# A change to a kernel

A Trainium2 kernel in raw Bass. Each change is traced through the code before it is run; then its result is given, and at the end why.

## The inputs

From the reference program:

~~~python
kernel_name = 'mk_macaron_d1_jaxref_r8_cd50b3'
~~~

The reference program's inputs, by name, type and shape:

~~~text
L0_attn_x: float32 [8, 512, 128]
L0_attn_time_mix_k: float32 [1, 1, 128]
L0_attn_time_mix_v: float32 [1, 1, 128]
L0_attn_time_mix_r: float32 [1, 1, 128]
L0_attn_time_decay: float32 [128]
L0_attn_time_first: float32 [128]
L0_attn_Wk: float32 [128, 128]
L0_attn_Wv: float32 [128, 128]
L0_attn_Wr: float32 [128, 128]
L0_attn_Wo: float32 [128, 128]
L0_ffn_gate_w: float32 [128, 8]
L0_ffn_w1: float32 [8, 128, 512]
L0_ffn_w3: float32 [8, 128, 512]
L0_ffn_w2: float32 [8, 512, 128]
~~~

## The kernel

This version passes the check below. Parts that the changes do not touch are left out, as marked.

~~~python
from collections import Counter, namedtuple
from contextlib import ExitStack
import concourse.bass as bass
from concourse import mybir
ALU = mybir.AluOpType
ACT = mybir.ActivationFunctionType
AX = mybir.AxisListType
F32 = mybir.dt.float32
F16 = mybir.dt.float16
BF16 = mybir.dt.bfloat16
I32 = mybir.dt.int32
U8 = mybir.dt.uint8
P = 128
B, S, D = 8, 512, 128
# ... lines 15 to 21 stand in the diff
RUNS = len(UNITS)
SET = tuple(r % R1 for r in range(RUNS))
SETS = max(SET) + 1
U0 = tuple(sum(UNITS[r // R1 * R1:r]) for r in range(RUNS))
UG = max(UNITS)
JG = UG * JU
T = 128
STEPS = tuple((u * S * TOPK + E * (T - 1)) // T for u in UNITS)
SINGLES = E + 1
PAIRS = tuple((n - SINGLES) // 2 for n in STEPS)
NQ = tuple(n + SINGLES for n in PAIRS)
ROWS = tuple(max(STEPS[g::R1]) * T for g in range(SETS))
START = tuple(sum(STEPS[:r]) for r in range(RUNS + 1))
# ... lines 35 to 37 left out
UPW, DNW = 4 * F // 2, FC * D
WORDS = UPW + DNW
EPS = 1e-5
WS = 64.0
# ... lines 42 to 48 left out
RING = 6
# ... lines 50 to 53 left out
MIX = [("combine", 0), ("mstats", 1), ("mrsqrt", 1), ("mnorm", 2), ("hi_m", 2), ("lo_m", 2), ("turn_m", 4),
       ("xT", 4), ("pk", 5), ("k", 5), ("pv", 5), ("v", 5), ("peak", 5), ("pr", 6), ("r", 6), ("gaps", 6),
       ("exps", 7), ("exps2", 7), ("sum_a", 8), ("sum_b", 9), ("weigh", 9), ("divide", 10), ("divide2", 11),
       ("att", 11), ("out", 13), ("add", 13)]
CHOOSE = [("pick", 0), ("pick2", 0), ("count", 2), ("place", 2), ("place2", 2), ("scatter", 2), ("tiles", 3),
          ("weights", 3)]
FINISH = [("combine", 0), ("write", 3)]
MIX_DONE = [step for step, _ in MIX].index("att") + 1
HOLDS = [("turn", "A", "xnT"), ("turn_m", "A", "xT"), ("pv", "A", "v"), ("out", "A", "add"), ("count", "A", "place2"),
# ... lines 63 to 71 stand in the diff
ROOM = {"dve": 2.1, "act": 1.8}
RATE = 1.6
EARLY = -1
LEAD = 2
Chain = namedtuple("Chain", "steps run unit start follows done")
def make_plan():
    chains = []
    def chain(steps, run, b, first, follows=()):
        chains.append(Chain(steps, run, b, first, list(follows), []))
# ... lines 81 to 86 left out
    for run in range(2, R1):
        route(run, [chain(NORM, run, b, 0) for b in range(UNITS[run])])
    for g in range(R1):
        for b in range(UNITS[g]):
            mixed[U0[g] + b] = gathered[g, b] = chain(MIX, g, b, 10 ** 6)
        for run in range(R1, RUNS):
            if U0[run] + UNITS[run] in range(U0[g] + 1, U0[g] + UNITS[g] + 1):
                route(run, [chain(NORM, run, b, 0, [mixed[U0[run] + b]]) for b in range(UNITS[run])])
    for run in range(R1, RUNS - 1):
# ... lines 96 to 110 stand in the diff
                for c in range(TOPK)]
        waiting.append((due, ready, name, run, b, many))
    held, load, room = {}, Counter(), 0
    left = {run: UNITS[run] * JU * TOPK for run in range(1, RUNS)}
    clock, tile, entered = -1, -1, -1
    while tile < TILES - 1 or any(len(c.done) < len(c.steps) for c in chains):
        clock += 1
        if tile < TILES - 1 and not any(tile + 1 > START[run] - LEAD and left[run] for run in left):
            tile += 1
        wanted = set()
        for eng in ROOM:
            load[eng] = max(0, load[eng] - ROOM[eng])
        for run in range(RUNS - 1):
# ... lines 124 to 129 left out
        while room >= 1 and any(w[1] <= clock for w in waiting):
            first = min(w for w in waiting if w[1] <= clock)
            _, _, name, run, b, many = first
# ... lines 133 to 135 left out
            if not many:
                waiting.remove(first)
# ... lines 138 to 140 left out
        for k, (steps, run, b, start, follows, done) in enumerate(chains):
            lane = [c for c in chains[:k] if c.steps is steps]
            while len(done) < len(steps):
                step, at = steps[len(done)]
                due = done[-1] + at - steps[len(done) - 1][1] if done else start
                takes = [what for name, what, _ in HOLDS if name == step]
                frees = [what for _, what, name in HOLDS if name == step]
                if (clock < due or any(len(c.done) <= len(done) for c in lane[-1:])
                        or any(len(c.done) < len(c.steps) or c.done[-1] >= clock for c in follows)):
                    break
                if wanted & set(takes):
                    break
                if any(held.get(what) is not None for what in takes if what not in frees):
                    wanted.update(takes)
                    break
# ... lines 156 to 162 stand in the diff
                for what in takes:
                    held[what] = k
                for eng in COST:
                    load[eng] += COST[eng].get(step, 0)
                done.append(clock)
                plan.append((tile, step, run, b))
                if step == "scatter":
                    ask(clock + 1, START[run] - 3, "scatter", run, 0)
    last = [(TILES, step, RUNS - 1, b) for step in ("gather", "combine", "write") for b in range(UNITS[-1])]
# ... lines 172 to 179 left out
    run = run_of(t)
# ... lines 181 to 184 left out
TILE_OF = [tile_of(t) for t in range(TILES)]
FIRST_STEP = [next(t for t in range(TILES) if TILE_OF[t][0] == q) for q in range(QSTART[RUNS])]
def last_step(q):
    return FIRST_STEP[q] + TILE_OF[FIRST_STEP[q]][2] - 1
def wait(eng, sem, value):
    if not isinstance(value, int) or value > 0:
        eng.wait_ge(sem, value)
def in_order(tile, step, before_tiles=None):
    for _, name, run, b in (p for p in PLAN if p[0] == EARLY):
        step(name, run, b)
    if before_tiles:
        before_tiles()
    for t in range(TILES):
        tile(t)
        for _, name, run, b in (p for p in PLAN if p[0] == t):
            step(name, run, b)
def last_steps(step):
    for _, name, run, b in (p for p in PLAN if p[0] == TILES):
        step(name, run, b)
def macaron_kernel(nc, x, channel_vecs, att_w, gate, w1, w3, w2, out):
    with ExitStack() as ctx:
        def sb(name, shape, dt=F32):
            return ctx.enter_context(nc.sbuf_tensor(name, shape, dt))
        def ps(name, shape, dt=F32):
            return ctx.enter_context(nc.psum_tensor(name, shape, dt))
        def sem(name):
            return ctx.enter_context(nc.semaphore(name))
        rows_in = [nc.dram_tensor(f"rows_in{g}", (ROWS[g], 2 * D), F16, kind="Internal").ap() for g in range(SETS)]
# ... lines 213 to 216 left out
        gate_w = sb("gate_w", [P, E])
        att_raw = sb("att_raw", [P, 4, D])
        qkv_f = sb("qkv_f", [P, 6, D])
        qkv_w = sb("qkv_w", [P, 6, 2, D], F16)
        vecs = sb("vecs", [P, 5])
# ... lines 222 to 226 left out
        upper = sb("upper", [P, P], BF16)
        ones16 = sb("ones16", [P, P], BF16)
        zrow = sb("zrow", [P, 2 * D], F16)
        e_desc = sb("e_desc", [P, JG, E])
        t_iota = sb("t_iota", [P, max(PAIRS + (SINGLES,)), E])
        stats = sb("stats", [P, JU, 6])
        mv = sb("mv", [P, B, JU, 2])
        var = sb("var", [P, B, JU])
        bits = sb("bits", [P, B, JU], I32)
        rstd = sb("rstd", [P, B, JU])
        shift = sb("shift", [P, B, JU])
        nwt = sb("nwt", [P, B, JU])
        xn = sb("xn", [P, XSLOTS, JU, D])
# ... lines 240 to 258 stand in the diff
        eid = sb("eid", [P, QSTART[RUNS]], I32)
        rin = sb("rin", [P, SLOTS, 2, 2 * D], F16)
        rT = sb("rT", [P, 2, 2, 2 * T], F16)
        sil = sb("sil", [P, 2, FC * T])
        h = sb("h", [P, RING, FC * T])
        yrow = sb("yrow", [P, YSLOTS, D])
        yg = sb("yg", [P, UG, TOPK, JU, D])
# ... lines 266 to 269 left out
        stage_w = shared[:].rearrange("p (a k f) -> p a k f", a=2, k=E)
        used = [0]
        def part(cols):
            used[0] += cols
            return shared[:, used[0] - cols:used[0]]
        pp, aa, bb = (part(S + 1) for _ in range(3))
        dd, mn, e1, kv, num, den, tm, att = (part(S) for _ in range(8))
        mxx, e2 = (part(2 * S).rearrange("p (a s) -> p a s", a=2) for _ in range(2))
        pa = [ps(f"pa{q}", [P, FC * T]) for q in range(2)]
        pb = [ps(f"pb{q}", [P, FC * T]) for q in range(2)]
        pT = ps("pT", [P, 2, 2 * T], F16)
        py = ps("py", [P, D])
# ... lines 282 to 288 stand in the diff
        s_fill = [sem(f"rows_zeroed{g}") for g in range(SETS)]
        s_const = sem("const_made")
        s_uphi = sem("up_hi_made")
        s_uplo = sem("up_lo_made")
        s_qf = sem("qkv_folded")
        s_qhi = sem("qkv_hi_made")
        s_qlo = sem("qkv_lo_made")
        s_wexp = sem("decay_exp_made")
# ... lines 297 to 301 left out
        s_afull = sem("bankA_full")
        s_aread = sem("bankA_read")
        s_bfull = sem("bankB_full")
        s_bread = sem("bankB_read")
# ... lines 306 to 309 left out
        s_scat = [sem(f"scattered{g}") for g in range(SETS)]
# ... lines 311 to 327 left out
        up_w = ffn_w[:, :, 0:UPW].bitcast(F16).rearrange("p e (a f) -> p e a f", a=4)
        block = ctx.enter_context(nc.Block())
        A_STEPS = ("turn", "turn_m", "pv", "out", "count")
        B_STEPS = ("logits", "pk", "pr", "count")
        NORMS = ("norm", "mnorm")
# ... lines 333 to 339 left out
        @block.sync
        def _(sp):
            xv = x.rearrange("b (j p) d -> p (b j) d", p=P)
            ov = out.rearrange("b (j p) d -> p (b j) d", p=P)
# ... lines 344 to 370 stand in the diff
                if t == START[run]:
                    sp.wait_ge(s_scat[SET[run]], 16 * TOPK * JU * sum(UNITS[SET[run]:run + 1:R1]))
                wait(sp, s_turn, q - SLOTS + 1)
                at = (t - START[run]) * T
                sp.dma_start(rin[:, q % SLOTS, 0:n, :],
                             rows_in[SET[run]][at:at + n * T, :].rearrange("(n p) c -> p n c", p=P)
                             ).then_inc(s_rin[q % SLOTS], 16)
            def store(t):
                run = run_of(t)
                at = (t - START[run]) * T
                sp.wait_ge(s_yrow, t + 1)
                sp.dma_start(rows_out[SET[run]][at:at + T, :], yrow[:, t % YSLOTS, :]
                             ).then_inc(s_yst[t % YSLOTS], 16)
            def step(name, run, b):
                if name == "write":
                    u, js = units(run, b)
                    sp.wait_ge(s_comb, count(("combine",), ("combine", run, b)))
                    sp.dma_start(ov[:, js, :], xres[:, js, :]).then_inc(s_out, 16)
# ... lines 389 to 398 left out
            sp.wait_ge(s_out, 16 * B)
        @block.gpsimd
        def _(pool):
            pool.memset(ident[:], 0.0).then_inc(s_const, 1)
            pool.memset(upper[:], 0.0).then_inc(s_const, 1)
# ... lines 404 to 410 left out
            pool.iota(e_desc[:], [[0, JG], [-1, E]], E, 0, allow_small_or_imprecise_dtypes=True).then_inc(s_const, 1)
            pool.iota(t_iota[:], [[1, max(PAIRS + (SINGLES,))], [0, E]], 0, 0, allow_small_or_imprecise_dtypes=True).then_inc(s_const, 1)
            def scatter(run, b, j, c):
                g = SET[run]
                at = (U0[run] + b) * JU + j
# ... lines 416 to 423 stand in the diff
            def gather(run, b, j, c):
                at = (U0[run] + b) * JU + j
                if (b, j, c) == (0, 0, 0):
                    for k in range(YSLOTS):
                        pool.wait_ge(s_yst[k], 16 * len(range(k, START[run + 1], YSLOTS)))
                if (j, c) == (0, 0):
                    before = [p[1:] for p in PLAN if p[1] == "gather" and p[3] == b]
                    at_b = before.index(("gather", run, b))
                    if at_b:
                        pool.wait_ge(s_comb, count(("combine",), ("combine", before[at_b - 1][1], b)))
                pool.indirect_dma_start(
                    yg[:, b, c, j, :], None, rows_out[SET[run]][0:STEPS[run] * T, :],
                    bass.IndirectOffsetOnAxis(ap=slot[:, c, at:at + 1], axis=0)).then_inc(s_gat[b], 16)
            def every(run, units):
                return [(run, b, j, c) for b in units for j in range(JU) for c in range(TOPK)]
            for one in every(0, range(UNITS[0])):
                scatter(*one)
            for gate, name, *one in TRANSFERS:
                wait(pool, s_h, gate)
                if name == "scatter":
                    scatter(*one)
                else:
                    gather(*one)
            for one in every(RUNS - 1, range(UNITS[-1])):
# ... lines 448 to 459 stand in the diff
                n = TILE_OF[FIRST_STEP[q]][2] * T
                act.wait_ge(s_turn, q + 1)
                if q >= 2:
                    act.wait_ge(s_up3, last_step(q - 2) + 1)
                act.activation(rT[:, q % 2, :, 0:n], pT[:, :, 0:n], ACT.Copy).then_inc(s_rT, 1)
            def copy_y(t):
                act.wait_ge(s_y, t + 1)
                wait(act, s_yst[t % YSLOTS], 16 * (t // YSLOTS))
                act.activation(yrow[:, t % YSLOTS, :], py[:], ACT.Copy).then_inc(s_yrow, 1)
            def tile(t):
                if t + 1 < TILES and TILE_OF[t + 1][1] == 0:
                    copy_T(TILE_OF[t + 1][0])
                act.wait_ge(s_up1, t + 1)
                act.activation(sil[:, t % 2, :], pa[t % 2][:], ACT.Silu, scale=1.0 / WS).then_inc(s_sil, 1)
                if t >= SKEW:
                    copy_y(t - SKEW)
            def normalise(name, run, b):
                u, js = units(run, b)
                i, at = count(NORMS, (name, run, b)), xn_slot(name, run, b)
                scale = "mrsqrt" if name == "mnorm" else "rsqrt"
                act.wait_ge(s_rstd, count(RSQRTS, (scale, run, 0 if (scale, run < 2) == ("rsqrt", True) else b)))
                if i > XSLOTS:
                    order = [p[1:] for p in PLAN if p[1] in NORMS]
                    old, orun, ob = order[i - XSLOTS - 1]
                    act.wait_ge(s_lo, count(("lo", "lo_m"), ("lo" if old == "norm" else "lo_m", orun, ob)))
                    if old == "norm":
                        act.wait_ge(s_afull, count(A_STEPS, ("turn", orun, ob)))
                for j in range(JU):
                    ins = act.activation(xn[:, at, j, :], xres[:, js, :][:, j, :], ACT.Identity,
                                         bias=shift[:, u, j:j + 1], scale=rstd[:, u, j:j + 1])
                ins.then_inc(s_xn, 1)
# ... lines 491 to 496 stand in the diff
                    src = ("norm" if name == "hi" else "mnorm", run, b)
                    act.wait_ge(s_xn, count(NORMS, src))
                    act.activation(parts[:, js, 0:D], xn[:, xn_slot(*src), :, :], ACT.Copy).then_inc(s_hi, 1)
                if name == "xnT":
                    act.wait_ge(s_afull, count(A_STEPS, ("turn", run, b)))
                    wait(act, s_bfull, count(("xnT",), me) and last_logits(run, b))
                    act.activation(xnT[:], bkA[:], ACT.Copy).then_inc(s_aread, 1)
                if name == "keep":
                    act.wait_ge(s_bfull, count(B_STEPS, ("logits", run, b)))
                    wait(act, s_chosen, run)
                    act.activation(logit[:, b * JU:(b + 1) * JU, :],
                                   bkB[:, 0:JU * E].rearrange("p (j e) -> p j e", e=E), ACT.Copy).then_inc(s_bread, 1)
                if name == "count":
                    act.wait_ge(s_chosen, run + 1)
                    jg = JU * UNITS[run]
                    act.activation(ed[:, 0, 0:jg], ed[:, 1, 0:jg], ACT.Tanh, scale=0.5).then_inc(s_ed, 1)
                if name == "xT":
                    act.wait_ge(s_afull, count(A_STEPS, ("turn_m", run, b)))
                    act.activation(xT[:, u % 2, :, 2:S + 2], bkA[:].bitcast(F16).rearrange("p (h s) -> p h s", h=2),
                                   ACT.Copy).then_inc(s_aread, 1)
                if name == "k":
                    act.wait_ge(s_bfull, count(B_STEPS, ("pk", run, b)))
                    wait(act, s_att, count(("att",), ("att", run, b)) - 2)
                    act.activation(kk[:, u % 2, :], bkB[:], ACT.Copy, scale=1.0 / WS).then_inc(s_bread, 1)
                if name == "v":
                    act.wait_ge(s_afull, count(A_STEPS, ("pv", run, b)))
                    act.activation(vv[:, u % 2, :], bkA[:], ACT.Copy, scale=0.5 / WS).then_inc(s_aread, 1)
                if name == "r":
                    act.wait_ge(s_bfull, count(B_STEPS, ("pr", run, b)))
                    act.activation(tr[:, u % 2, :], bkB[:], ACT.Tanh, scale=0.5 / WS).then_inc(s_bread, 1)
# ... lines 527 to 529 left out
                    act.activation(e1, mn, ACT.Exp)
                if name == "exps2":
                    act.activation(e2[:], mxx[:], ACT.Exp, scale=-1.0).then_inc(s_exp, 1)
            def last_logits(run, b):
# ... lines 534 to 540 stand in the diff
        def _(dve):
            chained = [0]
            def link(ins):
                chained[0] += 1
                ins.then_inc(s_chain, 1)
                dve.wait_ge(s_chain, chained[0])
# ... lines 547 to 552 stand in the diff
            def statistics(run, b):
                u, js = units(run, b)
                for j in range(JU):
                    ins = dve.bn_stats(stats[:, j, :], xres[:, js, :][:, j, :])
                link(ins)
                for j in range(JU):
                    ins = dve.bn_aggr(mv[:, u, j, :], stats[:, j, :])
# ... lines 560 to 572 stand in the diff
                u, js = units(run, b)
                src = ("norm" if name == "lo" else "mnorm", run, b)
                dve.wait_ge(s_xn, count(NORMS, src))
                dve.wait_ge(s_hi, count(("hi", "hi_m"), (SPLITS[src[0]], run, b)))
                dve.tensor_tensor(parts[:, js, D:2 * D], xn[:, xn_slot(*src), :, :], parts[:, js, 0:D],
# ... lines 578 to 584 stand in the diff
                    dve.wait_ge(s_const, 7)
                    dve.wait_ge(s_bread, max(count(B_STEPS, ("logits", run, b)) for b in range(UNITS[run])))
                src = masked if c else lg
                link(dve.tensor_reduce(mx[c][:, 0:jg], src, AX.X, ALU.max))
                link(dve.tensor_tensor(first, src, per_token(mx[c]), ALU.is_equal))
                link(dve.tensor_tensor(first, first, e_desc[:, 0:jg, :], ALU.mult))
                link(dve.tensor_reduce(kx[:, 0:jg], first, AX.X, ALU.max))
                link(dve.tensor_tensor(picked, e_desc[:, 0:jg, :], per_token(kx), ALU.is_equal))
                if c == 0:
                    link(dve.scalar_tensor_tensor(masked, picked, -BIG, lg, ALU.mult, ALU.add))
# ... lines 595 to 652 stand in the diff
                                  ALU.mult).then_inc(s_eid, 1)
            def expert_weights(run):
                jg = JU * UNITS[run]
                js = slice(U0[run] * JU, U0[run] * JU + jg)
                dve.wait_ge(s_ed, run + 1)
# ... lines 658 to 666 stand in the diff
                dve.tensor_scalar(wfull[:], wfull[:], wdec[:, 0:1], None, ALU.add)
                for i in range(3):
# ... lines 669 to 682 stand in the diff
                                         ALU.mult, ALU.subtract).then_inc(s_qlo, 1)
            def tile(t):
                dve.wait_ge(s_sil, t + 1)
                dve.wait_ge(s_up3, t + 1)
                if t >= RING:
                    dve.wait_ge(s_y, last_step(TILE_OF[t - RING][0]) + 1)
                dve.tensor_tensor(h[:, t % RING, :], sil[:, t % 2, :], pb[t % 2][:], ALU.mult).then_inc(s_h, 1)
            def combine(run, b):
                u, js = units(run, b)
                runs = [p[2] for p in PLAN if p[1] == "gather" and p[3] == b]
                dve.wait_ge(s_gat[b], 16 * TOPK * JU * (runs.index(run) + 1))
                for c in range(TOPK):
                    for j in range(JU):
                        xj = xres[:, js, :][:, j, :]
                        ins = dve.scalar_tensor_tensor(xj, yg[:, b, c, j, :], wts[:, c, u * JU + j:u * JU + j + 1],
                                                       xj, ALU.mult, ALU.add)
                    if c == 0:
                        link(ins)
                ins.then_inc(s_comb, 1)
                dve.wait_ge(s_comb, count(("combine",), ("combine", run, b)))
# ... lines 703 to 708 stand in the diff
                    if name == "stats" and run < R1:
                        dve.wait_ge(s_x[run], 16)
                    statistics(run, b)
                if name in ("rsqrt", "mrsqrt"):
                    rsqrt(slice(u, u + (UNITS[run] if name == "rsqrt" and run < 2 else 1)))
                if name in ("lo", "lo_m"):
                    parts_lo(name, run, b)
                if name == "pick":
# ... lines 717 to 723 left out
                if name == "tiles":
# ... lines 725 to 727 left out
                if name == "peak":
                    dve.wait_ge(s_bread, count(B_STEPS, ("pk", run, b)))
                    link(dve.tensor_tensor_scan(pp[:, 1:], wfull[:], k, NEG, ALU.add, ALU.max))
                    link(dve.scalar_tensor_tensor(dd, pp[:, 0:S], vecs[:, 4:5], k, ALU.subtract, ALU.subtract))
                if name == "gaps":
# ... lines 733 to 735 left out
                    dve.tensor_scalar(mxx[:, 1, :], dd, wdec[:, 1:2], 0.0, ALU.add, ALU.max).then_inc(s_min, 1)
                if name == "sum_a":
                    dve.wait_ge(s_exp, count(("exps2",), ("exps2", run, b)))
                    dve.wait_ge(s_aread, count(A_STEPS, ("pv", run, b)))
# ... lines 740 to 744 left out
                if name == "weigh":
                    dve.tensor_tensor(num, num, aa[:, 0:S], ALU.add)
                    dve.tensor_tensor(den, bb[:, 0:S], e2[:, 0, :], ALU.add).then_inc(s_sums, 1)
                    dve.wait_ge(s_sums, count(("weigh",), ("weigh", run, b)))
                if name == "divide":
                    dve.wait_ge(s_bread, count(B_STEPS, ("pr", run, b)))
# ... lines 751 to 754 left out
                if name == "att":
                    link(dve.reciprocal(tm[:, 3 * S // 4:], den[:, 3 * S // 4:]))
                    dve.tensor_tensor(att, num, tm, ALU.mult).then_inc(s_att, 1)
                if name == "add":
                    u, js = units(run, b)
                    at = count(A_STEPS, ("out", run, b))
                    dve.wait_ge(s_afull, at)
# ... lines 762 to 768 stand in the diff
            pe.wait_ge(s_const, 7)
            weight_bytes = ffn_w[:].rearrange("p e w -> p (e w)").bitcast(U8)
            def turn_tile(q):
                pe.wait_ge(s_rin[q % SLOTS], 16 * (q // SLOTS + 1))
                wait(pe, s_rT, q)
                for n in range(TILE_OF[FIRST_STEP[q]][2]):
                    for part in range(2):
                        mm = pe.transpose(pT[:, part, n * T:(n + 1) * T],
                                          rin[:, q % SLOTS, n, part * D:(part + 1) * D], ident16[:])
                mm.then_inc(s_turn, 1)
            def up(t, bank, w):
                q, half, n = TILE_OF[t]
                cols = n * T
                for i in range(FC // n):
                    c = half * (FC // n) + i
                    for k, (wp, xp) in enumerate(((0, 0), (0, 1), (1, 0))):
                        at = 2 * ((w + wp) * F + c * P)
                        mm = pe.matmul(bank[:, i * cols:(i + 1) * cols],
# ... lines 787 to 789 left out
            def down(t):
                q, block, n = TILE_OF[t]
                cols, per = n * T, FC // n
                wait(pe, s_yrow, t)
                for c in range(FC):
                    w = weight_bytes[:, bass.ds(experts[q] * 4 + 4 * (UPW + c * D), 4 * D)].bitcast(F32)
                    at = c % per * cols + block * T
                    mm = pe.matmul(py[:], h[:, (FIRST_STEP[q] + c // per) % RING, at:at + T], w, start=(c == 0),
                                   stop=(c == FC - 1))
                mm.then_inc(s_y, 1)
            experts = {}
            def load_experts(run):
                pe.wait_ge(s_eid, run + 1)
                _, found = nc.values_load_multi_w_load_instructions(
# ... lines 804 to 808 left out
            def tile(t):
                q, half, _ = TILE_OF[t]
                if t in START:
                    load_experts(run_of(t))
                if half == 0:
                    pe.wait_ge(s_rT, q + 1)
                wait(pe, s_h, t - 1)
                up(t, pa[t % 2], 0).then_inc(s_up1, 1)
                if t + 1 < TILES and TILE_OF[t + 1][1] == 0:
                    turn_tile(TILE_OF[t + 1][0])
                up(t, pb[t % 2], 2).then_inc(s_up3, 1)
                if t >= SKEW:
                    down(t - SKEW)
            def bank_free(s_read, uses):
                wait(pe, s_read, uses - 1)
            def project(u, i, bank):
                n = 0
                for f, start in ((i, 2), (3 + i, 1)):
                    for wp, xp in ((0, 0), (0, 1), (1, 0)):
                        mm = pe.matmul(bank[:], qkv_w[:, f, wp, :], xT[:, u % 2, xp, start:start + S],
# ... lines 829 to 831 left out
            def step(name, run, b):
                u, js = units(run, b)
                me = (name, run, b)
                if name in A_STEPS:
                    bank_free(s_aread, count(A_STEPS, me))
                if name in B_STEPS:
                    bank_free(s_bread, count(B_STEPS, me))
                if name == "turn":
                    pe.wait_ge(s_xn, count(NORMS, ("norm", run, b)))
                    for j in range(JU):
# ... lines 842 to 848 stand in the diff
                                       start=True, stop=True)
# ... lines 850 to 859 stand in the diff
                    for part in range(2):
                        for j in range(JU):
                            mm = pe.transpose(a16[:, part * S + j * P:part * S + (j + 1) * P],
                                              parts[:, u * JU + j, part * D:(part + 1) * D], ident16[:])
                    mm.then_inc(s_afull, 1)
                if name == "pk":
                    pe.wait_ge(s_qlo, 1)
                    pe.wait_ge(s_aread, count(A_STEPS, ("turn_m", run, b)))
                    project(u, 0, bkB).then_inc(s_bfull, 1)
                if name == "pv":
                    project(u, 1, bkA).then_inc(s_afull, 1)
                if name == "pr":
                    project(u, 2, bkB).then_inc(s_bfull, 1)
                if name == "out":
                    pe.wait_ge(s_att, count(("att",), ("att", run, b)))
                    for j in range(JU):
                        mm = pe.matmul(bkA[:, j * P:(j + 1) * P], att[:, j * P:(j + 1) * P], att_raw[:, 3, :],
                                       start=True, stop=True)
                    mm.then_inc(s_afull, 1)
            def weights_in():
                turn_tile(0)
                pe.wait_ge(s_uplo, E)
# ... lines 882 to 910 left out
~~~

## The check

Each version is built for the chip and then run in the instruction-level simulator with its race detector on. The run must end, and the outputs must be finite and agree with the reference within bounds. A version can fail by a data race, a semaphore race, a deadlock, NaN or inf, wrong values, a read of memory that it has not written, or a refusal by the build. The simulator fills memory that was never written with NaN and refuses most reads of bytes that still belong to an earlier tile. The race detector takes semaphore waits and drains, with what follows from them, as order. Queue order serves between TensorE's matmuls and transposes, except in the row-tile case below; on another engine it does not order a compute instruction's write after an earlier compute instruction's read, whatever the distance. It also counts as data races, when nothing orders them, two engines on one PSUM bank and 32-partition quadrant, reads included; two matmuls from different row tiles of one tiling mode into one bank and quadrant; and two Pool instructions in which different Q7 cores both read or both write the same 16 partitions, the cores being counted from each operand's start partition. A wait on an engine's compute instruction covers its earlier compute instructions. Most reads of SBUF or PSUM bytes last written under another tensor's name are refused, padding included.

## Change 1, to the kernel above

~~~diff
--- before.py
+++ after.py
@@ -15,7 +15,7 @@
 E, F, TOPK = 8, 512, 2
 FC = F // P
 JU = S // P
-FIRST = (2, 2, 2, 2)
+FIRST = (1, 2, 3, 2)
 SECOND = (3, 3, 2)
 UNITS = FIRST + SECOND
 R1 = len(FIRST)
@@ -63,9 +63,9 @@
          ("logits", "B", "keep"), ("pk", "B", "k"), ("pr", "B", "r"), ("count", "B", "place"),
          ("norm", "xn", "lo"), ("mnorm", "xn", "lo_m"), ("xnT", "xnT", "keep"), ("pick", "routing", "weights"),
          ("peak", "gaps", "exps2"), ("exps", "exps", "weigh"), ("sum_a", "sums", "att")]
-COST = {"dve": {"combine": 2.8, "stats": 1.7, "mstats": 1.7, "rsqrt": 2.5, "mrsqrt": 2.5, "lo": 0.7, "lo_m": 0.7,
+COST = {"dve": {"combine": 2.8, "stats": 1.7, "mstats": 1.7, "rsqrt": 2.3, "mrsqrt": 2.3, "lo": 0.7, "lo_m": 0.7,
                 "peak": 2.0, "gaps": 1.4, "sum_a": 1.9, "sum_b": 1.9, "weigh": 1.4, "divide": 1.6, "divide2": 1.8,
-                "att": 1.6, "add": 0.7, "pick": 1.6, "pick2": 1.8, "place": 4.0, "place2": 2.4, "tiles": 1.1,
+                "att": 1.6, "add": 0.7, "pick": 1.6, "pick2": 1.8, "place": 2.5, "place2": 1.6, "tiles": 1.1,
                 "weights": 0.3},
         "act": {"norm": 1.9, "mnorm": 1.9, "hi": 0.6, "hi_m": 0.6, "xnT": 0.6, "keep": 0.2, "xT": 1.0, "k": 0.6,
                 "v": 0.6, "r": 0.6, "exps": 1.9, "exps2": 2.3, "count": 0.2}}
@@ -96,15 +96,20 @@
         for b in range(UNITS[run]):
             gathered[run, b] = chain(FINISH, run, b, 10 ** 6)
     plan, early, one = [], range(UNITS[0]), range(UNITS[1])
-    plan += [(EARLY, "stats", 0, b) for b in early] + [(EARLY, "rsqrt", 0, 0)]
+    for b in early:
+        plan += [(EARLY, "stats", 0, b)]
+    plan += [(EARLY, "split", 0, 0), (EARLY, "rsqrt", 0, 0)]
     plan += [(EARLY, step, 0, b) for b in early for step in ("norm", "hi")]
-    plan += [(EARLY, "stats", 1, b) for b in one]
-    plan += [(EARLY, step, 0, b) for b in early for step in ("lo", "turn", "xnT", "logits", "keep")]
-    plan += [(EARLY, "rsqrt", 1, 0)]
-    plan += [(EARLY, step, 0, 0) for step, _ in CHOOSE[:2]]
-    plan += [(EARLY, "norm", 1, b) for b in one]
-    plan += [(EARLY, step, 0, 0) for step, _ in CHOOSE[2:]]
-    plan += [(EARLY, step, 1, b) for b in one for step in ("hi", "lo")]
+    plan += [(EARLY, "split", 0, 1)]
+    plan += [(EARLY, "lo", 0, b) for b in early]
+    for b in early:
+        plan += [(EARLY, step, 0, b) for step in ("turn", "xnT", "logits")]
+        plan += [(EARLY, "split", 0, 2 + e) for e in range(2) if b == UNITS[0] - 1]
+        plan += [(EARLY, "keep", 0, b)]
+    plan += [(EARLY, step, 0, 0) for step, _ in CHOOSE]
+    plan += [(EARLY, "stats", 1, b) for b in one] + [(EARLY, "split", 0, 4), (EARLY, "rsqrt", 1, 0)]
+    plan += [(EARLY, "split", 0, e) for e in range(5, E)]
+    plan += [(EARLY, step, 1, b) for b in one for step in ("norm", "hi", "lo")]
     transfers, waiting = [], []
     def ask(ready, due, name, run, b):
         many = [(u, j, c) for u in ([b] if name == "gather" else range(UNITS[run])) for j in range(JU)
@@ -156,7 +161,7 @@
                 if (step == "xT" and any(c.done and len(c.done) < MIX_DONE for c in lane[:-1])
                         or step == "keep" and any(len(c.done) < 2 or c.done[1] >= clock for c in chains
                                                   if c.steps is CHOOSE and c.run < run)
-                        or any(step in COST[eng] and load[eng] >= ROOM[eng] for eng in COST)):
+                        or run != 1 and any(step in COST[eng] and load[eng] >= ROOM[eng] for eng in COST)):
                     break
                 for what in frees:
                     held[what] = None
@@ -240,19 +245,21 @@
         parts = sb("parts", [P, B * JU, 2 * D], F16)
         xnT = sb("xnT", [P, S])
         logit = sb("logit", [P, JG, E])
-        rt = [sb(f"rt{i}", [P, JG, E]) for i in range(3)]
-        pick = [sb(f"pick{i}", [P, JG, E]) for i in range(2)]
+        rt = [sb(f"rt{i}", [P, JG, E]) for i in range(2)]
+        picks = sb("picks", [P, TOPK, JG, E])
+        placed = sb("placed", [P, TOPK, JG, E])
         mx = [sb(f"mx{i}", [P, JG]) for i in range(2)]
         kx = sb("kx", [P, JG])
         chosen = sb("chosen", [P, JG, E], BF16)
-        cnt = sb("cnt", [P, E * JG])
-        run_s = sb("run_s", [P, E * JG])
-        one_s = sb("one_s", [P, E * JG])
-        ne = sb("ne", [P, 12, E])
+        one_s = sb("one_s", [P, E])
         nei = sb("nei", [P, 3, E], I32)
+        kp = sb("kp", [P, 2, E])
+        pc = sb("pc", [P, 1 + E])
+        sc = sb("sc", [P, 1 + E])
+        ne = sb("ne", [P, 5, E])
         tcmp = sb("tcmp", [P, max(NQ), E])
         teid = sb("teid", [P, max(NQ)])
-        slotf = sb("slotf", [P, 2, JG])
+        slotf = sb("slotf", [P, TOPK, JG])
         slot = sb("slot", [P, 2, B * JU], I32)
         wts = sb("wts", [P, 2, B * JU])
         ed = sb("ed", [P, 2, JG])
@@ -282,7 +289,9 @@
         bkA = ps("bkA", [P, S])
         bkB = ps("bkB", [P, S])
         s_x = [sem(f"x_in{g}") for g in range(R1)]
-        s_small = sem("small_in")
+        s_gate = sem("gate_in")
+        s_vecs = sem("vecs_in")
+        s_attw = sem("att_w_in")
         s_stage = [sem(f"stage_in{i}") for i in range(E)]
         s_w2 = sem("w2_in")
         s_zrow = sem("zrow_made")
@@ -344,27 +353,33 @@
             def load_x(g):
                 js = slice(U0[g] * JU, (U0[g] + UNITS[g]) * JU)
                 sp.dma_start(xres[:, js, :], xv[:, js, :]).then_inc(s_x[g], 16)
-            def fill(g):
-                sp.dma_start(rows_in[g].rearrange("(p r) c -> p r c", p=P),
-                             zrow[:, None, :].to_broadcast([P, ROWS[g] // P, 2 * D])).then_inc(s_fill[g], 16)
-            load_x(0)
-            sp.dma_start(gate_w[:], gate).then_inc(s_small, 16)
-            sp.dma_start(vecs[:], channel_vecs).then_inc(s_small, 16)
-            load_x(1)
-            sp.wait_ge(s_zrow, 1)
-            fill(0)
-            for e in range(E):
+            def fill(g, start, end):
+                rows = rows_in[g][start:end, :].rearrange("(r p) c -> p r c", p=P)
+                sp.dma_start(rows, zrow[:, None, :].to_broadcast([P, (end - start) // P, 2 * D])).then_inc(s_fill[g], 16)
+            def stage(e):
                 for n, a in enumerate((w1, w3)):
                     sp.dma_start(stage_w[:, n, e, :], a[e, :, :]).then_inc(s_stage[e], 16)
-                if e == 1:
-                    sp.dma_start(att_raw[:], att_w).then_inc(s_small, 16)
+            load_x(0)
+            sp.dma_start(gate_w[:], gate).then_inc(s_gate, 16)
+            sp.dma_start(vecs[:], channel_vecs).then_inc(s_vecs, 16)
+            stage(0)
+            stage(1)
+            load_x(1)
+            for e in range(2, E):
+                stage(e)
+            sp.wait_ge(s_zrow, 1)
+            fill(0, 0, STEPS[0] * T)
+            sp.dma_start(att_raw[:], att_w).then_inc(s_attw, 16)
             for e in range(E):
                 sp.dma_start(ffn_w[:, e, UPW:WORDS].rearrange("p (c d) -> p c d", d=D),
                              w2[e, :, :].rearrange("(c p) d -> p c d", p=P)).then_inc(s_w2, 16)
             for g in range(1, R1):
-                fill(g)
+                fill(g, 0, STEPS[g] * T)
                 if g > 1:
                     load_x(g)
+            for g in range(SETS):
+                if ROWS[g] > STEPS[g] * T:
+                    fill(g, STEPS[g] * T, ROWS[g])
             def load(q):
                 t = FIRST_STEP[q]
                 run, n = run_of(t), TILE_OF[t][2]
@@ -416,8 +431,7 @@
                 if (b, j, c) == (0, 0, 0):
                     pool.wait_ge(s_slots, run + 1)
                     pool.wait_ge(s_lo, max(count(("lo", "lo_m"), ("lo", run, i)) for i in range(UNITS[run])))
-                    if run < R1:
-                        pool.wait_ge(s_fill[g], 16)
+                    pool.wait_ge(s_fill[g], 16 if run < R1 or ROWS[g] == STEPS[g] * T else 32)
                 pool.indirect_dma_start(
                     rows_in[g][:], bass.IndirectOffsetOnAxis(ap=slot[:, c, at:at + 1], axis=0),
                     parts[:, at, :], None).then_inc(s_scat[g], 16)
@@ -448,12 +462,12 @@
                 gather(*one)
         @block.scalar
         def _(act):
-            act.wait_ge(s_small, 16 * 3)
+            act.wait_ge(s_vecs, 16)
             act.activation(wdec[:, 0:1], vecs[:, 3:4], ACT.Exp).then_inc(s_wexp, 1)
-            def split_weights():
-                for e in range(E):
-                    act.wait_ge(s_stage[e], 32)
-                    act.activation(up_w[:, e, 0::2, :], stage_w[:, :, e, :], ACT.Copy, scale=WS).then_inc(s_uphi, 1)
+            def split(e):
+                act.wait_ge(s_stage[e], 32)
+                act.activation(up_w[:, e, 0::2, :], stage_w[:, :, e, :], ACT.Copy, scale=WS).then_inc(s_uphi, 1)
+            def split_mix():
                 act.wait_ge(s_qf, 1)
                 act.activation(qkv_w[:, :, 0, :], qkv_f[:], ACT.Copy, scale=WS).then_inc(s_qhi, 1)
             def copy_T(q):
@@ -491,6 +505,8 @@
             def step(name, run, b):
                 u, js = units(run, b)
                 me = (name, run, b)
+                if name == "split":
+                    split(b)
                 if name in NORMS:
                     normalise(name, run, b)
                 if name in ("hi", "hi_m"):
@@ -534,7 +550,7 @@
                 i = count(("logits",), ("logits", run, b))
                 order = [p[1:] for p in PLAN if p[1] == "logits"]
                 return count(B_STEPS, order[i - 2]) if i >= 2 else 0
-            in_order(tile, step, before_tiles=lambda: (split_weights(), copy_T(0)))
+            in_order(tile, step, before_tiles=lambda: (copy_T(0), split_mix()))
             for t in range(TILES - SKEW, TILES):
                 copy_y(t)
         @block.vector
@@ -547,6 +563,8 @@
             dve.memset(zrow[:], 0.0).then_inc(s_zrow, 1)
             dve.memset(ones16[:], 1.0)
             dve.memset(one_s[:], 1.0)
+            dve.memset(pc[:, 0:1], 0.0)
+            dve.memset(sc[:, 0:1], 0.0)
             dve.memset(wfull[:], 0.0)
             dve.memset(eid[:], 0)
             link(dve.memset(xT[:, :, :, 0:2], 0.0))
@@ -560,13 +578,17 @@
                 link(ins)
             def rsqrt(bs):
                 v, r, w = var[:, bs, :], rstd[:, bs, :], nwt[:, bs, :]
-                link(dve.tensor_scalar(v, mv[:, bs, :, 1], EPS, None, ALU.add))
+                third = 8.0 / 3.0
+                link(dve.tensor_scalar(v, mv[:, bs, :, 1], EPS, third * third, ALU.add, ALU.mult))
                 link(dve.tensor_scalar(bits[:, bs, :], v.bitcast(I32), 1, None, ALU.logical_shift_right))
                 link(dve.tensor_scalar(r.bitcast(I32), bits[:, bs, :], -1.0, float(MAGIC), ALU.mult, ALU.add))
-                for _ in range(3):
-                    link(dve.tensor_tensor(w, r, r, ALU.mult))
-                    link(dve.scalar_tensor_tensor(w, w, -0.5, v, ALU.mult, ALU.mult))
-                    link(dve.scalar_tensor_tensor(r, w, 1.5, r, ALU.add, ALU.mult))
+                link(dve.tensor_tensor(w, r, r, ALU.mult))
+                link(dve.tensor_tensor(w, w, v, ALU.mult))
+                link(dve.scalar_tensor_tensor(w, w, -10.0 / 3.0, w, ALU.add, ALU.mult))
+                link(dve.scalar_tensor_tensor(r, w, 5.0, r, ALU.add, ALU.mult))
+                link(dve.tensor_tensor(w, r, r, ALU.mult))
+                link(dve.scalar_tensor_tensor(w, w, -0.5 / (third * third), v, ALU.mult, ALU.mult))
+                link(dve.scalar_tensor_tensor(r, w, 1.5, r, ALU.add, ALU.mult))
                 dve.scalar_tensor_tensor(shift[:, bs, :], mv[:, bs, :, 0], -1.0, r, ALU.mult,
                                          ALU.mult).then_inc(s_rstd, 1)
             def parts_lo(name, run, b):
@@ -578,7 +600,7 @@
                                   ALU.subtract).then_inc(s_lo, 1)
             def pick_expert(run, c):
                 jg = JU * UNITS[run]
-                lg, masked, first, picked = logit[:, 0:jg, :], rt[0][:, 0:jg, :], rt[1][:, 0:jg, :], pick[c][:, 0:jg, :]
+                lg, masked, first, picked = logit[:, 0:jg, :], rt[0][:, 0:jg, :], rt[1][:, 0:jg, :], picks[:, c, 0:jg, :]
                 def per_token(v):
                     return v[:, 0:jg, None].to_broadcast([P, jg, E])
                 if c == 0:
@@ -595,58 +617,47 @@
                 else:
                     wait(dve, s_ed, run)
                     dve.tensor_tensor(ed[:, 1, 0:jg], mx[1][:, 0:jg], mx[0][:, 0:jg], ALU.subtract)
-                    dve.tensor_tensor(chosen[:, 0:jg, :], pick[0][:, 0:jg, :], pick[1][:, 0:jg, :],
+                    dve.tensor_tensor(chosen[:, 0:jg, :], picks[:, 0, 0:jg, :], picks[:, 1, 0:jg, :],
                                       ALU.add).then_inc(s_chosen, 1)
             def place(run):
-                jg = JU * UNITS[run]
-                cnt_f, run_f = cnt[:, 0:E * jg], run_s[:, 0:E * jg]
-                cnt_e, run_e = (v.rearrange("p (e j) -> p e j", e=E) for v in (cnt_f, run_f))
+                pairs, singles, low, base, more = (ne[:, i, :] for i in range(5))
                 dve.wait_ge(s_bfull, count(B_STEPS, ("count", run, 0)))
-                dve.tensor_copy(cnt_e, bkB[:, 0:jg * E].rearrange("p (j e) -> p e j", e=E)).then_inc(s_bread, 1)
+                dve.tensor_scalar(nei[:, 0, :], bkB[:, 0:E], float(T - 1), None, ALU.add).then_inc(s_bread, 1)
                 dve.wait_ge(s_bread, count(B_STEPS, ("count", run, 0)))
-                link(dve.tensor_tensor_scan(run_f, one_s[:, 0:E * jg], cnt_f, 0.0, ALU.mult, ALU.add))
-                link(dve.tensor_reduce(ne[:, 0, :], cnt_e, AX.X, ALU.add))
-                link(dve.tensor_scalar(nei[:, 0, :], ne[:, 0, :], float(T - 1), None, ALU.add))
                 dve.tensor_scalar(nei[:, 1, :], nei[:, 0, :], T.bit_length() - 1, None, ALU.logical_shift_right)
                 link(dve.tensor_scalar(nei[:, 2, :], nei[:, 0, :], T.bit_length(), None, ALU.logical_shift_right))
-                link(dve.tensor_copy(ne[:, 1:3, :], nei[:, 1:3, :]))
-                link(dve.tensor_tensor_scan(ne[:, 3, :], one_s[:, 0:E], ne[:, 2, :], 0.0, ALU.mult, ALU.add))
-                link(dve.tensor_tensor(ne[:, 4, :], ne[:, 3, :], ne[:, 2, :], ALU.subtract))
-                link(dve.tensor_scalar(ne[:, 3:5, :], ne[:, 3:5, :], float(PAIRS[run]), None, ALU.min))
-                link(dve.tensor_tensor(ne[:, 5, :], ne[:, 3, :], ne[:, 4, :], ALU.subtract))
-                link(dve.scalar_tensor_tensor(ne[:, 6, :], ne[:, 5, :], -2.0, ne[:, 1, :], ALU.mult, ALU.add))
-                link(dve.tensor_tensor_scan(ne[:, 7, :], one_s[:, 0:E], ne[:, 6, :], 0.0, ALU.mult, ALU.add))
-                link(dve.tensor_tensor(ne[:, 8, :], ne[:, 7, :], ne[:, 6, :], ALU.subtract))
-                link(dve.tensor_scalar(ne[:, 8, :], ne[:, 8, :], float(T), float(2 * T * PAIRS[run]), ALU.mult, ALU.add))
-                link(dve.scalar_tensor_tensor(ne[:, 9, :], ne[:, 5, :], -2.0 * T, ne[:, 8, :], ALU.mult, ALU.add))
-                dve.scalar_tensor_tensor(ne[:, 10, :], ne[:, 4, :], 2.0 * T, ne[:, 9, :], ALU.mult, ALU.subtract)
-                link(dve.tensor_tensor(ne[:, 11, :], run_e[:, :, jg - 1], ne[:, 0, :], ALU.subtract))
-                link(dve.tensor_tensor(ne[:, 11, :], ne[:, 9, :], ne[:, 11, :], ALU.subtract))
-                link(dve.tensor_tensor(run_f, run_f, cnt_f, ALU.subtract))
-                link(dve.tensor_tensor(run_e, run_e, ne[:, 11, :, None].to_broadcast([P, E, jg]), ALU.add))
+                link(dve.tensor_copy(kp[:], nei[:, 1:3, :]))
+                link(dve.tensor_tensor_scan(pc[:, 1:], one_s[:], kp[:, 1, :], 0.0, ALU.mult, ALU.add))
+                link(dve.tensor_scalar(pc[:], pc[:], float(PAIRS[run]), None, ALU.min))
+                link(dve.tensor_tensor(pairs, pc[:, 1:], pc[:, 0:E], ALU.subtract))
+                link(dve.scalar_tensor_tensor(singles, pairs, -2.0, kp[:, 0, :], ALU.mult, ALU.add))
+                link(dve.tensor_tensor_scan(sc[:, 1:], one_s[:], singles, 0.0, ALU.mult, ALU.add))
+                link(dve.tensor_scalar(low, sc[:, 0:E], float(T), float(2 * T * PAIRS[run]), ALU.mult, ALU.add))
+                link(dve.scalar_tensor_tensor(base, pairs, -2.0 * T, low, ALU.mult, ALU.add))
+                link(dve.scalar_tensor_tensor(more, pc[:, 0:E], 2.0 * T, base, ALU.mult, ALU.subtract))
             def place2(run):
                 jg = JU * UNITS[run]
                 js = slice(U0[run] * JU, U0[run] * JU + jg)
-                run_e = run_s[:, 0:E * jg].rearrange("p (e j) -> p e j", e=E)
+                at, inside, both = rt[0][:, 0:jg, :], rt[1][:, 0:jg, :], placed[:, :, 0:jg, :]
+                def each(i):
+                    return ne[:, i, None, :].to_broadcast([P, jg, E])
                 dve.wait_ge(s_afull, count(A_STEPS, ("count", run, 0)))
-                dve.tensor_tensor(rt[0][:, 0:jg, :], bkA[:, 0:jg * E].rearrange("p (j e) -> p j e", e=E),
-                                  run_e.rearrange("p e j -> p j e"), ALU.add).then_inc(s_aread, 1)
+                dve.tensor_tensor(at, bkA[:, 0:jg * E].rearrange("p (j e) -> p j e", e=E), each(3),
+                                  ALU.add).then_inc(s_aread, 1)
                 dve.wait_ge(s_aread, count(A_STEPS, ("count", run, 0)))
-                at, inside = rt[0][:, 0:jg, :], rt[1][:, 0:jg, :]
-                link(dve.tensor_tensor(inside, at, ne[:, 8, None, :].to_broadcast([P, jg, E]), ALU.is_lt))
-                link(dve.tensor_tensor(inside, inside, ne[:, 10, None, :].to_broadcast([P, jg, E]), ALU.mult))
+                link(dve.tensor_tensor(inside, at, each(2), ALU.is_lt))
+                link(dve.tensor_tensor(inside, inside, each(4), ALU.mult))
                 link(dve.tensor_tensor(at, at, inside, ALU.add))
-                for c in range(TOPK):
-                    link(dve.tensor_tensor(rt[1 + c][:, 0:jg, :], rt[0][:, 0:jg, :], pick[c][:, 0:jg, :], ALU.mult))
-                for c in range(TOPK):
-                    link(dve.tensor_reduce(slotf[:, c, 0:jg], rt[1 + c][:, 0:jg, :], AX.X, ALU.add))
+                link(dve.tensor_tensor(both, picks[:, :, 0:jg, :], at[:, None, :, :].to_broadcast([P, TOPK, jg, E]),
+                                       ALU.mult))
+                link(dve.tensor_reduce(slotf[:, :, 0:jg], both, AX.X, ALU.add))
                 dve.tensor_copy(slot[:, :, js], slotf[:, :, 0:jg]).then_inc(s_slots, 1)
             def tiles(run):
                 np, nq = PAIRS[run], NQ[run]
-                dve.tensor_tensor(tcmp[:, 0:np, :], t_iota[:, 0:np, :], ne[:, 3, None, :].to_broadcast([P, np, E]),
+                dve.tensor_tensor(tcmp[:, 0:np, :], t_iota[:, 0:np, :], pc[:, None, 1:].to_broadcast([P, np, E]),
                                   ALU.is_ge)
                 link(dve.tensor_tensor(tcmp[:, np:nq, :], t_iota[:, 0:SINGLES, :],
-                                       ne[:, 7, None, :].to_broadcast([P, SINGLES, E]), ALU.is_ge))
+                                       sc[:, None, 1:].to_broadcast([P, SINGLES, E]), ALU.is_ge))
                 te = teid[:, 0:nq]
                 link(dve.tensor_reduce(te, tcmp[:, 0:nq, :], AX.X, ALU.add))
                 dve.tensor_scalar(eid[:, QSTART[run]:QSTART[run + 1]], te, float(E - 1), float(WORDS), ALU.min,
@@ -658,9 +669,15 @@
                 half = 0.25 / WS
                 dve.tensor_scalar(wts[:, 0, js], ed[:, 0, 0:jg], -half, half, ALU.mult, ALU.add)
                 dve.tensor_scalar(wts[:, 1, js], ed[:, 0, 0:jg], half, half, ALU.mult, ALU.add)
+            def split(e):
+                dve.wait_ge(s_uphi, e + 1)
+                dve.scalar_tensor_tensor(up_w[:, e, 1::2, :], stage_w[:, :, e, :], WS, up_w[:, e, 0::2, :],
+                                         ALU.mult, ALU.subtract).then_inc(s_uplo, 1)
             def weights():
-                dve.wait_ge(s_small, 16 * 3)
+                dve.wait_ge(s_attw, 16)
+                dve.wait_ge(s_vecs, 16)
                 dve.wait_ge(s_wexp, 1)
+                dve.wait_ge(s_uplo, E)
                 dve.tensor_scalar(omix[:], vecs[:, 0:3], -1.0, 1.0, ALU.mult, ALU.add)
                 link(dve.tensor_scalar(wdec[:, 0:1], wdec[:, 0:1], -1.0, None, ALU.mult))
                 dve.tensor_tensor(wdec[:, 1:2], wdec[:, 0:1], vecs[:, 4:5], ALU.add)
@@ -669,14 +686,10 @@
                     dve.tensor_scalar(qkv_f[:, i, :], att_raw[:, i, :], vecs[:, i:i + 1], None, ALU.mult)
                     ins = dve.tensor_scalar(qkv_f[:, 3 + i, :], att_raw[:, i, :], omix[:, i:i + 1], None, ALU.mult)
                 ins.then_inc(s_qf, 1)
-                for e in range(E):
-                    dve.wait_ge(s_uphi, e + 1)
-                    dve.scalar_tensor_tensor(up_w[:, e, 1::2, :], stage_w[:, :, e, :], WS, up_w[:, e, 0::2, :],
-                                             ALU.mult, ALU.subtract).then_inc(s_uplo, 1)
-                dve.wait_ge(s_uplo, E)
                 dve.memset(pp[:, 0:1], NEG)
                 dve.memset(aa[:, 0:1], 0.0)
                 link(dve.memset(bb[:, 0:1], 0.0))
+            def split_mix():
                 dve.wait_ge(s_qf, 1)
                 dve.wait_ge(s_qhi, 1)
                 dve.scalar_tensor_tensor(qkv_w[:, :, 1, :], qkv_f[:], WS, qkv_w[:, :, 0, :],
@@ -703,6 +716,8 @@
             def step(name, run, b):
                 u, _ = units(run, b)
                 k, v, r = kk[:, u % 2, :], vv[:, u % 2, :], tr[:, u % 2, :]
+                if name == "split":
+                    split(b)
                 if name == "combine":
                     combine(run, b)
                 if name in ("stats", "mstats"):
@@ -762,7 +777,11 @@
                     dve.tensor_tensor(xres[:, js, :], xres[:, js, :], bkA[:].rearrange("p (j d) -> p j d", d=D),
                                       ALU.add).then_inc(s_aread, 1)
                     dve.wait_ge(s_aread, at)
-            in_order(tile, step, before_tiles=weights)
+            def tile_and_mix(t):
+                tile(t)
+                if t == 1:
+                    split_mix()
+            in_order(tile_and_mix, step, before_tiles=weights)
             last_steps(step)
         @block.tensor
         def _(pe):
@@ -842,7 +861,7 @@
                         mm = pe.transpose(bkA[:, j * P:(j + 1) * P], xn[:, xn_slot("norm", run, b), j, :], ident[:])
                     mm.then_inc(s_afull, 1)
                 if name == "logits":
-                    pe.wait_ge(s_small, 16 * 3)
+                    pe.wait_ge(s_gate, 16)
                     pe.wait_ge(s_aread, count(A_STEPS, ("turn", run, b)))
                     for j in range(JU):
                         mm = pe.matmul(bkB[:, j * E:(j + 1) * E], xnT[:, j * P:(j + 1) * P], gate_w[:],
@@ -850,10 +869,17 @@
                     mm.then_inc(s_bfull, 1)
                 if name == "count":
                     pe.wait_ge(s_chosen, run + 1)
-                    cols = UNITS[run] * JU * E
-                    cv = chosen[:].rearrange("p j e -> p (j e)")[:, 0:cols]
-                    pe.matmul(bkB[:, 0:cols], ones16[:], cv, start=True, stop=True).then_inc(s_bfull, 1)
-                    pe.matmul(bkA[:, 0:cols], upper[:], cv, start=True, stop=True).then_inc(s_afull, 1)
+                    jg = UNITS[run] * JU
+                    flat = chosen[:].rearrange("p j e -> p (j e)")
+                    for j in range(jg):
+                        mm = pe.matmul(bkB[:, 0:E], ones16[:], flat[:, j * E:(j + 1) * E], start=(j == 0),
+                                       stop=(j == jg - 1))
+                    mm.then_inc(s_bfull, 1)
+                    pe.matmul(bkA[:, 0:jg * E], upper[:], flat[:, 0:jg * E], start=True, stop=False)
+                    for j in range(1, jg):
+                        mm = pe.matmul(bkA[:, j * E:jg * E], ones16[:], flat[:, 0:(jg - j) * E], start=False,
+                                       stop=(j == jg - 1))
+                    mm.then_inc(s_afull, 1)
                 if name == "turn_m":
                     pe.wait_ge(s_lo, count(("lo", "lo_m"), ("lo_m", run, b)))
                     a16 = bkA[:].bitcast(F16)
~~~

### Trace

1. The diff, hunk by hunk.
- `FIRST = (1, 2, 3, 2)`: changes UNITS, U0, STEPS, PAIRS, ROWS.
- COST values and the `run != 1` load test: host-side plan only.
- Early plan: adds "split" steps and reorders run 0 and run 1 routing.
- Buffers: `rt` goes to 2, `picks`, `placed`, `kp`, `pc`, `sc` are new, `ne` and `one_s` are smaller, `cnt` and `run_s` go.
- Semaphores: `s_small` becomes `s_gate`, `s_vecs`, `s_attw`.
- SP: `fill(g, start, end)`, `stage(e)`, and a final loop of second fills on `s_fill[g]`.
- Pool: the `s_fill[g]` wait becomes 16 or 32.
- ACT: `split(e)` and `split_mix`, with `copy_T(0)` ahead of the latter.
- DVE: memsets of `pc` and `sc` column 0, new `rsqrt`, `pick_expert` on `picks`, new `place`, `place2`, `tiles`, `split`, `weights`, and `split_mix` after tile 1.
- PE: `s_gate`; "count" now accumulates over j in bkB and bkA.

2. Numbers. UNITS = (1,2,3,2,3,3,2), R1 = 4, RUNS = 7, SET = 0,1,2,3,0,1,2. U0 = 0,1,3,6,0,3,6. With (u*1024+1016)//128, STEPS = 15,23,31,23,31,31,23. PAIRS = 3,7,11,7,11,11,7. ROWS/T = max(15,31)=31, max(23,31)=31, max(31,23)=31, 23. UG stays 3, so JG = 12. Buffers shrink: one `rt`, `cnt`, `run_s` and most of `one_s` go (384 bytes each at 96 floats), against 768 for `placed`. No space question.

3. Early plan, splits. With UNITS[0] = 1 the order is split 0, 1, 2, 3, 4, then 5, 6, 7, which matches `dve.wait_ge(s_uphi, e + 1)`. ACT order is split0, norm, hi, split1, xnT, split2, split3, keep, count, split4 and on. DVE order is stats, split0, rsqrt, split1, lo, split2, split3, pick. Can they block each other? ACT split needs only `s_stage[e]` at 32. ACT norm needs rsqrt, which is behind DVE split0, which needs ACT split0, already ahead of norm. DVE split1 needs ACT split1, behind hi, which needs norm, which needs only rsqrt. No cycle closes.

4. Weights. DVE `weights` waits `s_uplo` E before writing `pp[:, 0:1]`, which shares `shared` with `stage_w`. Every uplo follows its uphi, so ACT's reads of the stage are over too. ACT then runs `copy_T(0)`, which waits s_turn 1. PE does `turn_tile(0)` as the first line of `weights_in`, needing only `s_rin` and thus the scatters. ACT `split_mix` waits `s_qf`, made by `weights`, which has no wait on a tile. DVE `split_mix` follows tile 1. `pk` waits `s_qlo`, and the MIX chain starts with combine of run 0, after its 15 tiles, so the delay cannot hang tile 0 or 1.

5. Small loads. `s_gate` covers `gate_w` before logits, `s_vecs` covers ACT's Exp and DVE's `weights`, `s_attw` covers `att_raw`. Each has one DMA and a wait for 16. "peak" reads `vecs` on DVE after `weights`.

6. rsqrt. v' = (var+eps)·64/9. With r near 1/sqrt(v'), w = r²v' near 1; ((w − 10/3)w + 5)r at w = 1 gives 8/3 · r, which is 1/sqrt(v). This is the cubic step (15−10w+3w²)/8 times 8/3. The magic seed's roughly 3.4% error falls to about 1e-4. The Newton step uses −0.5/(64/9)·v' = −0.5v, giving about 1e-8. Each dependent line is linked. Values hold.

7. PE count. bkB columns 0:8 accumulate all j with start only at j = 0. In bkA, start covers 0:jg*E, then step j adds ones @ block (m−j) to block m for j = 1..m, so block m receives totals of blocks 0..m−1. For run 0, jg = 4 gives widths 32, 24, 16, 8. The Trainium skill's PSUM page says a matmul without first_mm adds where the bit is set; the start matmul set all these columns. bkA and bkB are separate banks, and DVE waits for each one's full semaphore. No bank clash.

8. place and place2. `nei[:, 0]` is total + 127 per expert; shifts by 7 and 8 give tiles and pairs. `pc` is the clipped prefix with zero in front, `pairs` its difference, `singles` = tiles − 2·pairs. low = T·sc + 2T·PAIRS, base = low − 2T·pairs, more = 2T·pc − base. A rank below 2T·pairs gives at < low and lands at 2T·pc + rank; others stay at low + excess. These equal old ne 8, 9, 10. Column 0 of `pc` and `sc` is memset before the linked xT memset. `both` is [P,2,jg,8]; its AX.X reduce gives [P,2,jg] in `slotf`. DVE reads only one PSUM operand per instruction. `tiles` has its second compare linked, which covers the first before `pc` is rewritten. This closes.

9. Fill. SP issues `fill(0, 0, STEPS[0] * T)`, rows 0..1919 of rows_in[0], +16 on s_fill[0]. Then come att_w, w2, the other fills and load_x. Then the loop `if ROWS[g] > STEPS[g] * T` fires for g = 0 (rows 1920..3967) and g = 1 (2944..3967), each another +16 on the same s_fill[g]. For g = 2 and g = 3 it does not fire.

10. Pool's wait for run 0 is `pool.wait_ge(s_fill[g], 16 ...)`, with a total of 32 to come. Does anything hold the second fill until the first has landed, or until Pool has passed its wait? SP's printed code from the first fill to the last has only `sp.wait_ge(s_zrow, 1)`, ahead of both. No wait on s_fill, s_scat or s_slots stands between them. Could queue order serve? The Trainium skill's DMA page says completion is not FIFO per issuing engine, and that when two DMAs in flight share one semaphore, early completions of the later one fill the count of the earlier one. So 16 on s_fill[0] may be reached with the second fill's increments.

11. Consequence: the wait for 16 can be met by different increments. The first scatter could then overtake the zeroing of rows 0..1919. Run 1 has the same shape on s_fill[1]. Runs 4 and 5 wait 32, the full total, and are sound; runs 2, 3 and 6 wait 16 with a single fill. Other shared semaphores hold: s_stage waits its full 32, s_rin's next increment waits s_turn, s_yst's store waits s_yrow, and s_gat's next gather waits s_comb. The s_fill partial wait is unlike all of these.

12. Weighing. Arithmetic, PSUM use and plan order close. The fault is the partial wait on s_fill[0] and s_fill[1] with two unordered DMA increments, independent of data. The same hole leaves scatter against fill unordered in DRAM, so a data race report is second. If the detector took one SP queue's DMAs as completing in order, the version would pass. The forecast is a semaphore race at Pool's first scatter.

Verdict before the run: it fails with a semaphore race (chance of passing: 27 in 100).

### Result

The version failed with a semaphore race.

~~~text
SemaphoreRace: Pool (I-724) waits for semaphore $117 rows_zeroed0 >= 16, which can be met by SP (I-73) (incremented it to 16) and also by SP (I-88) (incremented it to 32): on hardware the wait may pass after either.
~~~

## Trying a fix

Steps 9 to 11 of the trace found this fault. `rows_zeroed0` is `s_fill[0]`; Pool's I-724 is run 0's wait for 16, and SP's I-73 and I-88 are its two unordered fills. `s_fill[1]` has the same slip. The second fills need semaphores of their own, so that early scatters need not wait for them.

~~~diff
--- before.py
+++ after.py
@@ -297,4 +297,5 @@
         s_zrow = sem("zrow_made")
         s_fill = [sem(f"rows_zeroed{g}") for g in range(SETS)]
+        s_rest = [sem(f"rest_zeroed{g}") for g in range(SETS)]
         s_const = sem("const_made")
         s_uphi = sem("up_hi_made")
@@ -356,5 +357,6 @@
             def fill(g, start, end):
                 rows = rows_in[g][start:end, :].rearrange("(r p) c -> p r c", p=P)
-                sp.dma_start(rows, zrow[:, None, :].to_broadcast([P, (end - start) // P, 2 * D])).then_inc(s_fill[g], 16)
+                done = s_rest[g] if start else s_fill[g]
+                sp.dma_start(rows, zrow[:, None, :].to_broadcast([P, (end - start) // P, 2 * D])).then_inc(done, 16)
             def stage(e):
                 for n, a in enumerate((w1, w3)):
@@ -432,7 +434,9 @@
                     pool.wait_ge(s_slots, run + 1)
                     pool.wait_ge(s_lo, max(count(("lo", "lo_m"), ("lo", run, i)) for i in range(UNITS[run])))
-                    pool.wait_ge(s_fill[g], 16 if run < R1 or ROWS[g] == STEPS[g] * T else 32)
+                    pool.wait_ge(s_fill[g], 16)
+                    if run >= R1 and ROWS[g] > STEPS[g] * T:
+                        pool.wait_ge(s_rest[g], 16)
                 pool.indirect_dma_start(
-                    rows_in[g][:], bass.IndirectOffsetOnAxis(ap=slot[:, c, at:at + 1], axis=0),
+                    rows_in[g][0:STEPS[run] * T, :], bass.IndirectOffsetOnAxis(ap=slot[:, c, at:at + 1], axis=0),
                     parts[:, at, :], None).then_inc(s_scat[g], 16)
             def gather(run, b, j, c):
~~~

Each fill semaphore now receives one increment of 16, so every wait on it has one meaning. Runs 4 and 5 wait for the remainder too. The scatter's destination is cut to its run's rows, disjoint from a second fill in flight beside run 0 or 1; its base stays row 0, as in `gather`. Four semaphores are added. The risks are how the build treats the sliced destination, and another fault of this large change that the first one hid. Chance of passing: 77 in 100.

The patched version passed the check.

The pass confirms that separate semaphores close the race; the patched version was not run on a chip. It cures the fault, keeps both split fills, and adds for runs 4 and 5 only the wait they already had. `s_rest[2]` and `s_rest[3]` receive no increment, so "Each fill semaphore now receives one increment of 16" holds for the other six. The sliced destination was not run alone and is not proven necessary.

## Why change 1 failed

The rule, from the message, is that a wait must not be satisfiable by increments other than those meant, unless order rules the others out. The passing kernel issued one whole `fill(g)` per set and waited 16, so nothing else could fill the count.

The fault can give wrong results on a chip. The scatter could start while rows 0..1919 are still being zeroed, and late zeros could overwrite scattered rows. The 14 DMAs between the two fills of set 0 do not order them.

The trace in hindsight. Steps 9 to 11 decided it, and they hold. The result settles step 12's doubt: the checker does not take one SP queue's DMAs as completing in order. The patched version keeps the new `rsqrt`, `place`, count matmuls and split order of steps 3 to 8, so these pass in the simulator. It also passes without the data race that was ranked second.

To carry over. When one DMA is split into two that increment the same semaphore, check every wait for less than the new total: unless something orders the second DMA after that wait, or after the first DMA's completion, wait for the new total or give each part its own semaphore.
